# A change to a kernel

A Trainium2 kernel in raw Bass. Each change is traced through the code before it is run; then its result is given, and at the end why.

## The inputs

From the reference program:

~~~python
kernel_name = 'mk_sandwich_d1_jaxref_r8_1482c4'
_drawn_inputs = setup_inputs
def setup_inputs(seed: int=0):
    np.random.seed(seed)
    _w = jnp.asarray
    def _L0_attn_setup():
        import jax, jax.numpy as jnp
        import numpy as np
        B, N, E = (2, 256, 256)
        H, D = (16, 128)
        BASE = 10000.0
        def rope(t, offset=0):
            d = t.shape[-1]
            pos = jnp.arange(t.shape[1], dtype=jnp.float32) + offset
            inv = BASE ** (-jnp.arange(0, d, 2, dtype=jnp.float32) / d)
            ang = pos[:, None] * inv[None, :]
            cos = jnp.cos(ang)[None, :, None, :]
            sin = jnp.sin(ang)[None, :, None, :]
            t1, t2 = (t[..., :d // 2], t[..., d // 2:])
            return jnp.concatenate([t1 * cos - t2 * sin, t2 * cos + t1 * sin], axis=-1)
        key = jax.random.key(seed)
        ks = jax.random.split(key, 6)
        s = lambda k, shape, fan: jax.random.normal(k, shape, jnp.float32) / np.sqrt(fan)
        return {'x': jax.random.normal(ks[0], (B, N, E), jnp.float32), 'Wq': s(ks[1], (H * D, E), E), 'Wkv': s(ks[2], (2 * D, E), E), 'Wkvh': s(ks[3], (2 * H, E), E), 'Wg': s(ks[4], (2 * H, E), E), 'Wout': s(ks[5], (E, H * D), H * D)}
    _L0_attn_in = _L0_attn_setup()
    def _L0_ffn_setup():
        import jax, jax.numpy as jnp
        import numpy as np
        GROUP_SIZE = 64
        def ternary_quant(w_fp32, g=GROUP_SIZE):
            w = w_fp32.astype(jnp.bfloat16)
            w_g = w.reshape(-1, g)
            scale = jnp.clip(jnp.mean(jnp.abs(w_g), axis=-1, keepdims=True), 1e-08, None)
            q = jnp.clip(jnp.round(w_g / scale), -1, 1)
            w_hat = (q * scale).reshape(w.shape)
            return w + jax.lax.stop_gradient(w_hat - w)
        def rms_norm(x):
            eps = jnp.finfo(x.dtype).eps.astype(jnp.float32)
            xf = x.astype(jnp.float32)
            inv = jax.lax.rsqrt(jnp.mean(xf * xf, axis=-1, keepdims=True) + eps)
            return (xf * inv).astype(x.dtype)
        key = jax.random.key(seed)
        k1, k2, k3 = jax.random.split(key, 3)
        B, S, D = (2, 256, 256)
        H = 4 * D
        x = jax.random.normal(k1, (B, S, D), dtype=jnp.float32).astype(jnp.bfloat16)
        w_gate_up = jax.random.normal(k2, (2 * H, D), dtype=jnp.float32) * 0.02
        w_proj = jax.random.normal(k3, (D, H), dtype=jnp.float32) * 0.02
        return {'x': x, 'w_gate_up': w_gate_up, 'w_proj': w_proj}
    _L0_ffn_in = _L0_ffn_setup()
    _d = {'L0_attn_x': _L0_attn_in['x'], 'L0_attn_Wq': _L0_attn_in['Wq'], 'L0_attn_Wkv': _L0_attn_in['Wkv'], 'L0_attn_Wkvh': _L0_attn_in['Wkvh'], 'L0_attn_Wg': _L0_attn_in['Wg'], 'L0_attn_Wout': _L0_attn_in['Wout'], 'L0_ffn_w_gate_up': _L0_ffn_in['w_gate_up'], 'L0_ffn_w_proj': _L0_ffn_in['w_proj']}
    _x0 = _d['L0_attn_x']
    _d['L0_attn_x'] = jax.random.normal(jax.random.fold_in(jax.random.key(seed), 1), (16, 256, 256), dtype=_x0.dtype)
    del _x0
    return _d
def setup_inputs(seed=0):
    import zlib
    import numpy as np
    out = dict(_drawn_inputs(seed))
    spreads = {}
    factors = {}
    for name, (base, spread) in spreads.items():
        noise = np.random.default_rng([zlib.crc32(name.encode()), seed]).standard_normal(out[name].shape)
        drawn = base * np.exp(spread * noise) if base else spread * noise
        out[name] = jnp.asarray(drawn.astype(out[name].dtype))
    for name, factor in factors.items():
        out[name] = (out[name] * factor).astype(out[name].dtype)
    return out
~~~

## The kernel

This version passes the check below. Parts that the changes do not touch are left out, as marked.

~~~python
from contextlib import ExitStack
import numpy as np
import concourse.bass as bass
from concourse import mybir
F32 = mybir.dt.float32
F32R = mybir.dt.float32r
BF16 = mybir.dt.bfloat16
ACT = mybir.ActivationFunctionType
ALU = mybir.AluOpType
AX = mybir.AxisListType
P = 128
BATCH, N, E = 16, 256, 256
H, D = 16, 128
FF = 4 * E
# ... lines 15 to 22 left out
PAIRS = H // HP
# ... lines 24 to 27 left out
LAG = dict(project=0, cos=0, swap=0, key=0, rope=1, score=1, softmax=2, turn=3, value=4, out=5)
DRAIN = LAG["out"] + 3
VH_STEP = 1
FRONT = dict(turn=0, split=0, split_lo=1, keys=1, gates=2, gates_one=2, key_swap=2, key_cos=3, key_sin=3, key_rope=4,
             decay_a=3, decay_b=4, coef=5, weigh=5, sum=5, store=6, made=5, taken=5, turned=6, values_hi=7, values_lo=7, vh=7)
AHEAD = dict(stats_a=3, stats_b=4, invert=5, norm_a=6, norm_b=7)
FIRST = dict(stats_a=0, stats_b=0, invert=0, norm_a=1, norm_b=1, turn=2, split=2, split_lo=3, keys=3, gates=4,
             gates_one=4, key_swap=4, key_cos=5, key_sin=5, key_rope=6, decay_a=5, decay_b=6, coef=6, weigh=6, sum=6,
# ... lines 36 to 47 left out
ROUND = 2 * PAIRS
ROWS_STEP = 1
KH_LEAD = 2
PLACE_DVE = {PAIRS - 6: 0, PAIRS - 4: 1, PAIRS - 2: 2, PAIRS: 3}
PLACE_POOL = {PAIRS: 4, PAIRS + 1: 5}
def sandwich_kernel(nc, x, wq, wkv, wkvh, wg, wout, wgu, wproj, rope, out):
    ctx = ExitStack()
    with ctx:
# ... lines 56 to 60 left out
        wq_hi = sb("wq_hi", [P, ET, H, D], F32R)
        wq_lo = sb("wq_lo", [P, ET, H, D], F32R)
# ... lines 63 to 66 left out
        wo_hi = sb("wo_hi", [P, H, E], F32R)
        wo_lo = sb("wo_lo", [P, H, E], F32R)
        tables = sb("tables", [P, 4, N])
        ident = sb("ident", [P, P])
# ... lines 71 to 80 left out
        vh_col = [sb(f"vh_col{i}", [P, NT, 2 * H]) for i in range(2)]
# ... lines 82 to 99 left out
        q_rot = [carve(HP, N) for _ in range(2)]
        q_cos = [carve(HP, N) for _ in range(2)]
        q_swap = [carve(HP, N) for _ in range(2)]
        kh_all = [carve(HP, N) for _ in range(4)]
# ... lines 104 to 107 left out
        T = [carve(HP, 3 * P) for _ in range(2)]
        k_head = [carve(HP, N) for _ in range(2)]
# ... lines 110 to 112 left out
        gate_e = carve(N)
# ... lines 114 to 116 left out
        kv_cum = [carve(N) for _ in range(2)]
# ... lines 118 to 120 left out
        w_words = [carve(FF // 2) for _ in range(4)]
        w_bf, w_signs, w_other, w_tern = (a.bitcast(BF16) for a in w_words)
        keys_at = used[0]
        keys = [carve(N) for _ in range(2)][::-1]
# ... lines 125 to 130 left out
        QF = 4
        stage_q0 = spare[:, 0:QF * E].rearrange("p (h e) -> p h e", e=E)
        used[0] = w_stage_at
        stage_q1 = carve(H - QF, E)
# ... lines 135 to 140 left out
        w_final = [carve(FF // 2) for _ in range(CHUNKS)]
# ... lines 142 to 145 left out
        hid = [carve(FT, N) for _ in range(2)]
        x2n = [carve(NT, E) for _ in range(2)]
        assert used[0] <= y_at
        used[0] = T_at
        sig = [carve(FC * N) for _ in range(2)]
        zn = [carve(NT, E) for _ in range(2)]
# ... lines 152 to 183 left out
        kh_dram = nc.dram_tensor("kh_rows", [BATCH, H, N], F32, kind="Internal").ap()
        psum = ctx.enter_context(nc.psum_tensor("psum", [P, 8, 512], F32))
        bank = [psum[:, i, :] for i in range(8)]
        Q_BANK, O_BANK, Y_BANK, F_BANK = bank[0], bank[5], bank[6], bank[7]
        S_BANK, PT_BANK = bank[1:3], bank[3:5]
# ... lines 189 to 195 left out
        w_turned, w_hi_done, w_lo_done = sem("w_turned"), sem("w_hi_done"), sem("w_lo_done")
# ... lines 197 to 199 left out
        kg_ready, k_swapped, k_cos_done, k_sin_done, k_ready = (
            sem(k) for k in ("kg_ready", "k_swapped", "k_cos_done", "k_sin_done", "k_ready"))
        gate_exp, gate_one, decay_done, coef_done, kvw_done, cum_done = (
            sem(k) for k in ("gate_exp", "gate_one", "decay_done", "coef_done", "kvw_done", "cum_done"))
# ... lines 204 to 211 left out
        q_ready, q_swapped, q_cosined, q_sined, q_roped = (
            sem(k) for k in ("q_ready", "q_swapped", "q_cosined", "q_sined", "q_roped"))
# ... lines 214 to 219 left out
        wt_rows, wt_in, wt_stored, wt_back = (sem(f"wt_{k}") for k in ("rows", "in", "stored", "back"))
# ... lines 221 to 265 left out
        def chunks_done(c0, of=1):
# ... lines 267 to 289 left out
            for s in range(FDRAIN):
                step(BATCH, s)
        def x2_rows(u, i):
            return x2n[i] if u else xn
        def place_at(g0, s, where):
            if isinstance(g0, int) and g0 + s >= STEPS - PAIRS:
                return where.get(g0 + s - (STEPS - PAIRS))
        def x_tiles(g0):
            return x_batch(g0, NT * E // PAIRS)
# ... lines 299 to 307 stand in the diff
        turns += [(("o", 2 * i), wo_hi, wo_lo) for i in range(H // 2)]
        turns = [(*a, b, max([i + 1 for i in range(n) if turn_banks[i] == b], default=0))
                 for n, (a, b) in enumerate(zip(turns, turn_banks))]
        def turn_target(what, w):
            if what == "kv":
                return w[:, :, :], lambda b: b.rearrange("p (k c) -> p k c", k=ET)
            if what == "hg":
                return w[:, :, 0:4 * H], lambda b: b[:, 0:ET * 4 * H].rearrange("p (k c) -> p k c", k=ET)
            kind, h = what
# ... lines 317 to 319 left out
        def is_first(g0, s):
            return isinstance(g0, int) and g0 + s == 0
        def later_turns(g0, s):
            if isinstance(g0, int) and g0 == 0 and s + 1 < len(LATER_STEPS):
                return range(LATER_STEPS[s], LATER_STEPS[s + 1])
            return ()
        @block.sync
        def _(sp):
# ... lines 328 to 331 left out
            sp.dma_start(stage_hg[0:2 * H, :], wkvh).then_inc(w_in["hg"], 16)
            sp.dma_start(stage_hg[2 * H:4 * H, :], wg).then_inc(w_in["hg"], 16)
            q_rows = wq.rearrange("(t p) e -> p t e", p=P)
            sp.dma_start(stage_q0, q_rows[:, 0:QF, :]).then_inc(w_in["q0"], 16)
            sp.dma_start(tables[:, :, :], rope).then_inc(tables_in, 16)
            sp.dma_start(X[:, NT:2 * NT, :], tile_rows[:, NT:2 * NT, :]).then_inc(x_second, 16)
            sp.dma_start(stage_q1, q_rows[:, QF:H, :]).then_inc(w_in["q1"], 16)
# ... lines 339 to 345 left out
            def store_kh(c0, par):
                row = kh_flat[bass.ds(address(c0 * (H * N // PAIRS)), H * N)]
                sp.wait_ge(cum_done, c0 + PAIRS)
                sp.dma_start(row.rearrange("(h n) -> h n", n=N), kv_cum[par][0:H, :]).then_inc(kh_stored, 16)
            def spread_kh(g0, p):
                g = g0 + p
                if isinstance(g, int) and not g < STEPS:
                    return
                row = kh_flat[bass.ds(address(g * (H * N // PAIRS)), HP * N)]
                at_least(sp, k_scaled, g - 3)
                if p % PAIRS == 0:
                    sp.wait_ge(kh_stored, g * (16 // PAIRS) + 16)
                elif is_first(g, -1):
                    sp.wait_ge(kh_stored, 16)
                sp.dma_start(kh_all[p % 4], row.rearrange("(h n) -> h n", n=N).partition_broadcast(P))\
                  .then_inc(kh_in[p % 4], 16)
            def batch(g0, par, steps):
                for s in range(steps):
                    if isinstance(g0, int) and g0 == STEPS - PAIRS and s == 0:
                        sp.wait_ge(wt_in, 16 + 16 * CHUNKS)
                        sp.wait_ge(wt_stored, 16 + 16 * CHUNKS)
                        for c in range(CHUNKS):
                            sp.dma_start(w_final[c], tern_dram[c]).then_inc(wt_back, 16)
# ... lines 369 to 375 stand in the diff
                        if c < CHUNKS - ET:
                            o = o.rearrange("p (t e) -> p t e", e=E)
                        sp.dma_start(o, i_).then_inc(wt_rows, 16)
                    if isinstance(g0, int) and g0 == 0 and s == PAIRS - 1:
                        sp.wait_ge(w_turned, len(turns))
                        sp.dma_start(w_stage.rearrange("p (t e) -> p t e", e=E), gu_rows[0]).then_inc(wt_in, 16)
                        sp.dma_start(X[:, half:TILES, :], tile_rows[:, half:TILES, :]).then_inc(x_rest, 16)
                    c0 = chunk_at(g0, s, "next_load")
                    if c0 is not None:
                        rows = rows_flat[bass.ds(address(c0 * (P * FF // ROUND) + P * FF // 2), P * FF)]
                        sp.wait_ge(wt_rows, 16 * CHUNKS)
                        sp.dma_start(w_stage, rows.rearrange("(p f) -> p f", f=FF)).then_inc(wt_in, 16)
                    c0 = chunk_at(g0, s, "store_chunk")
                    if c0 is not None:
                        rows = tern_flat[bass.ds(address(c0 * (P * FF // 2 // ROUND) - P * FF // 4), P * FF // 2)]
# ... lines 391 to 397 stand in the diff
            out_rows = out.rearrange("b (t p) e -> p (b t) e", p=P)
            with sp.Fori(0, BATCH - 3, 2) as u:
                for i in range(2):
                    rows = out_rows[:, bass.ds(address((u + i) * NT), NT), :]
                    sp.wait_ge(res_done, u + i + 1)
                    sp.dma_start(rows, res[i]).then_inc(stored[i], 16)
            sp.wait_ge(res_done, BATCH - 1)
            sp.dma_start(out_rows[:, TILES - 2 * NT:TILES - NT, :], res[0]).then_inc(stored[0], 16)
# ... lines 406 to 411 left out
        def _(pool):
            nc.gpsimd.memset(minus_half[:, :], -0.5).then_inc(zeroed, 1)
            nc.gpsimd.memset(ident[:, :], 0.0).then_inc(zeroed, 1)
# ... lines 415 to 419 left out
            for m in (ident, ident_bf):
# ... lines 421 to 425 left out
            def invert_x(c0):
# ... lines 427 to 430 left out
                nc.gpsimd.tensor_tensor(ln1_minus, ln1_agg[:, :, 0], minus_one, ALU.mult).then_inc(ln1_neg, PAIRS)
# ... lines 432 to 435 left out
                nc.gpsimd.tensor_tensor(ln1_bias, ln1_minus, ln1_rstd, ALU.mult).then_inc(ln1_biased, PAIRS)
            def key_sin(c0):
                pool.wait_ge(k_swapped, c0 + PAIRS)
                nc.gpsimd.tensor_tensor(k_swap, k_swap, sink, ALU.mult).then_inc(k_sin_done, PAIRS)
            def key_rope(c0, par):
                pool.wait_ge(k_sin_done, c0 + PAIRS)
                pool.wait_ge(k_cos_done, c0 + PAIRS)
                at_least(pool, k_scaled, c0 - PAIRS)
                nc.gpsimd.tensor_tensor(keys[par], k_cos, k_swap, ALU.add).then_inc(k_ready, PAIRS)
            def invert_y(c0):
# ... lines 446 to 448 left out
                nc.gpsimd.tensor_tensor(ln2_minus, ln2_agg[:, :, 0], minus_one, ALU.mult).then_inc(ln2_neg, PAIRS)
# ... lines 450 to 453 left out
                nc.gpsimd.tensor_tensor(ln2_bias, ln2_minus, ln2_rstd, ALU.mult).then_inc(ln2_biased, PAIRS)
# ... lines 455 to 458 left out
            def queries_sin(g0, s):
                at = pair_at(g0, s, LAG["rope"])
                if at:
                    g, p, _ = at
                    swap, spread = q_swap[p % 2], sinq.unsqueeze(1).to_broadcast([P, HP, N])
                    pool.wait_ge(q_swapped, g + 1)
                    nc.gpsimd.tensor_tensor(swap, swap, spread, ALU.mult).then_inc(q_sined, 1)
            def queries_add(g0, s):
                at = pair_at(g0, s, LAG["rope"])
                if at:
                    g, p, _ = at
                    pool.wait_ge(q_sined, g + 1)
                    pool.wait_ge(q_cosined, g + 1)
                    at_least(pool, s_ready, (g - 2) * HP + HP)
                    nc.gpsimd.tensor_tensor(q_rot[p % 2], q_cos[p % 2], q_swap[p % 2], ALU.add).then_inc(q_roped, 1)
            def scale_keys(g0, par, s):
                at = pair_at(g0, s, LAG["key"])
                if at:
                    g, p, _ = at
# ... lines 478 to 481 left out
                    nc.gpsimd.tensor_tensor(k_head[p % 2], keys[par].unsqueeze(1).to_broadcast([P, HP, N]), kh_all[p % 4],
                                            ALU.mult).then_inc(k_scaled, 1)
            def normalise(g0, s):
                at = pair_at(g0, s, LAG["softmax"])
                if at:
                    g, p, _ = at
# ... lines 488 to 490 left out
                    nc.gpsimd.tensor_tensor(tb, tb, r.unsqueeze(3).to_broadcast([P, HP, 3, P]), ALU.mult).then_inc(p_ready, 1)
            def weights_scale(g0, s):
                c0 = chunk_at(g0, s, "scale")
                if c0 is not None:
                    pool.wait_ge(wt_summed, chunks_done(c0))
                    nc.gpsimd.tensor_scalar(w_scale, w_sums, 1.0 / GROUP, 1e-8, ALU.mult, ALU.max).then_inc(wt_scaled, ROUND)
                    nc.gpsimd.tensor_scalar(w_half, w_sums, 0.5 / GROUP, 0.5e-8, ALU.mult, ALU.max)\
                        .then_inc(wt_scaled, ROUND)
                    nc.gpsimd.tensor_scalar(w_below, w_sums, -0.5 / GROUP, -0.5e-8, ALU.mult, ALU.min)\
# ... lines 500 to 505 left out
            def invert_x2(u):
# ... lines 507 to 510 left out
                nc.gpsimd.tensor_tensor(x2_minus, x2_agg[:, :, 0], minus_one, ALU.mult).then_inc(x2_neg, 1)
# ... lines 512 to 515 left out
                nc.gpsimd.tensor_tensor(x2_bias, x2_minus, x2_rstd, ALU.mult).then_inc(x2_biased, 1)
            def invert_z(u, i):
# ... lines 518 to 521 left out
                nc.gpsimd.tensor_tensor(z_minus, z_agg[:, :, 0], minus_one, ALU.mult).then_inc(z_neg, 1)
# ... lines 523 to 526 left out
                nc.gpsimd.tensor_tensor(z_bias, z_minus, z_rstd, ALU.mult).then_inc(z_biased, 1)
# ... lines 528 to 539 left out
            def step(u0, s):
# ... lines 541 to 549 left out
                at = unit_at(u0, s, FLAG["out"])
                if at and not last_unit(at[0]):
                    add_x(*at)
                at = unit_at(u0, s, FLAG["z"])
                if at:
                    invert_z(*at)
                at = unit_at(u0, s, FLAG["up"])
                if at:
                    split_hidden(*at, 2)
# ... lines 559 to 565 stand in the diff
                    scale_keys(g0, par, s)
                    c0 = front_at(g0, s, "invert")
                    if c0 is not None:
                        invert_x(c0)
                    c0 = tail_at(g0, s, "invert")
                    if c0 is not None:
                        invert_y(c0)
                    c0 = front_at(g0, s, "key_sin")
                    if c0 is not None:
                        key_sin(c0)
                    c0 = front_at(g0, s, "key_rope")
                    if c0 is not None:
                        key_rope(c0, 1 - par)
                    c0 = tail_at(g0, s, "add")
                    if c0 is not None:
                        residual(c0)
                    weights_scale(g0, s)
                    place_down(g0, s)
                    if first_unit_at(g0, s, "invert"):
                        invert_x2(0)
                    early_unit_step(g0, s, step)
# ... lines 587 to 595 stand in the diff
        def _(pe):
            def three_passes(o, pairs_hi_lo, start=True, stop=True, skip=False):
                passes = [ab for ah, al, bh, bl in pairs_hi_lo for ab in ((ah, bh), (ah, bl), (al, bh))]
                for i, (a, b) in enumerate(passes):
# ... lines 600 to 605 stand in the diff
                at_least(pe, w_lo_done, left)
                came = ("q0" if what[1] < QF else "q1") if kind == "q" else kind
                pe.wait_ge(w_in[came], 32 if kind == "hg" else 16)
                b = bank[b]
                if kind == "kv":
                    blocks = [(b[:, (k * 2 + t) * P:(k * 2 + t + 1) * P], stage_kv[:, t, k * P:(k + 1) * P])
                              for k in range(ET) for t in range(2)]
                elif kind == "hg":
                    blocks = [(b[:, k * 4 * H:(k + 1) * 4 * H], stage_hg[0:4 * H, k * P:(k + 1) * P]) for k in range(ET)]
                elif kind == "q":
                    stage, first = (stage_q0, what[1]) if what[1] < QF else (stage_q1, what[1] - QF)
                    blocks = [(b[:, (k * 2 + j) * P:(k * 2 + j + 1) * P], stage[:, first + j, k * P:(k + 1) * P])
                              for k in range(ET) for j in range(2)]
                else:
                    blocks = [(b[:, (j * ET + t) * P:(j * ET + t + 1) * P],
                               stage_o[:, t, (what[1] + j) * D:(what[1] + j + 1) * D])
                              for j in range(2) for t in range(ET)]
                for o, i_ in blocks:
                    n = i_.shape[0]
                    last = nc.tensor.transpose(o, i_, ident[0:n, 0:n])
                last.then_inc(w_turned, 1)
            def turn_x(c0, par):
                at_least(pe, vh_copied, c0)
                if c0 == 0:
                    for t in range(NT):
                        pe.wait_ge(ln1_done, (t + 1) * (PAIRS // NT))
                        for k in range(ET):
                            last = nc.tensor.transpose(FIRST_BANK[:, k * N + t * P:k * N + (t + 1) * P],
                                                       xn[:, t, k * P:(k + 1) * P], ident[:, :])
# ... lines 635 to 639 left out
                for k in range(ET):
                    for t in range(NT):
                        last = nc.tensor.transpose(F_BANK[:, k * N + t * P:k * N + (t + 1) * P],
                                                   xn[:, t, k * P:(k + 1) * P], ident[:, :])
                last.then_inc(xt_turned, PAIRS)
            def project_keys(c0, par):
                pe.wait_ge(xt_lo_done, c0 + PAIRS)
                xs = [(xt_hi[par][:, k, :], xt_lo[par][:, k, :]) for k in range(ET)]
                three_passes(F_BANK[:, 0:N], [(wkv_hi[:, k, 0:D], wkv_lo[:, k, 0:D], *xs[k]) for k in range(ET)])
                three_passes(F_BANK[:, N:2 * N], [(whg_hi[:, k, :], whg_lo[:, k, :], *xs[k]) for k in range(ET)])\
                    .then_inc(kg_ready, PAIRS)
            def first_keys():
                halves = ((F_BANK[:, 0:N], wkv_hi, wkv_lo, slice(0, D)), (F_BANK[:, N:2 * N], whg_hi, whg_lo, slice(0, P)))
                pe.wait_ge(w_lo_done, 2)
# ... lines 654 to 660 left out
                for o, hi, _, c in halves:
# ... lines 662 to 665 left out
            def project_values(c0, par):
                if c0 > 0:
                    pe.wait_ge(cum_done, c0 + PAIRS)
                b = F_BANK if c0 else FIRST_BANK
# ... lines 670 to 674 left out
            def make_values(c0, par):
                pe.wait_ge(cum_done, c0 + PAIRS)
                three_passes(F_BANK[:, 0:N], [(wkv_hi[:, k, D:2 * D], wkv_lo[:, k, D:2 * D], xt_hi[par][:, k, :],
                                               xt_lo[par][:, k, :]) for k in range(ET)]).then_inc(v_made, PAIRS)
            def turn_values(c0, par):
                pe.wait_ge(v_taken, c0 - PAIRS)
                for t in range(NT):
                    last = nc.tensor.transpose(F_BANK[:, N + t * 2 * H:N + (t + 1) * 2 * H],
                                               kv_cum[par][0:2 * H, t * P:(t + 1) * P], ident[0:2 * H, 0:2 * H])
                last.then_inc(vh_turned, PAIRS)
                for t in range(NT):
                    last = nc.tensor.transpose(F_BANK[:, t * D:(t + 1) * D], v_flat[:, t * P:(t + 1) * P], ident[:, :])
                last.then_inc(v_ready, PAIRS)
            def turn_vh(c0, par):
                pe.wait_ge(cum_done, c0 + PAIRS)
                pe.wait_ge(v_lo_done, c0 + PAIRS)
                for t in range(NT):
                    last = nc.tensor.transpose(F_BANK[:, t * 2 * H:(t + 1) * 2 * H], kv_cum[par][0:2 * H, t * P:(t + 1) * P],
                                               ident[0:2 * H, 0:2 * H])
                last.then_inc(vh_turned, PAIRS)
            def spread_first():
                pe.wait_ge(cum_done, PAIRS)
                for j in range(HP):
                    last = nc.tensor.matmul(S_BANK[0][:, j * N:(j + 1) * N], ident[0:2 * H, j:j + 1].to_broadcast([2 * H, P]),
                                            kv_cum[0][0:2 * H, :], start=True, stop=True, skip_group_check=True)
                last.then_inc(kh_spread, 1)
            def project(g0, par, s):
                at = pair_at(g0, s, LAG["project"])
                if at:
                    g, p, _ = at
                    if p == 0:
                        pe.wait_ge(xt_lo_done, g0 + PAIRS)
                    if g0 == 0:
                        pe.wait_ge(w_lo_done, 3 + p)
                    at_least(pe, q_swapped, g)
                    for j in range(HP):
                        h = p * HP + j
                        last = three_passes(Q_BANK[:, j * N:(j + 1) * N],
                                            [(wq_hi[:, k, h, :], wq_lo[:, k, h, :], xt_hi[par][:, k, :],
                                              xt_lo[par][:, k, :]) for k in range(ET)])
                    last.then_inc(q_ready, 1)
            def score(g0, par, s):
                at = pair_at(g0, s, LAG["score"])
                if at:
                    g, p, _ = at
# ... lines 720 to 722 left out
                    if is_first(g0, g):
                        pe.wait_ge(v_lo_done, PAIRS)
                    for j in range(HP):
                        sj = S_BANK[j]
# ... lines 727 to 731 left out
            def turn(g0, par, s):
                at = pair_at(g0, s, LAG["turn"])
                if at:
                    g, p, _ = at
                    tb = T[p % 2]
                    if isinstance(g0, int) and g == 0:
                        pe.wait_ge(w_lo_done, max(last_turn[3], last_turn[4]))
                    pe.wait_ge(p_ready, g + 1)
                    for j in range(HP):
                        b = PT_BANK[j]
                        at_least(pe, pt_lo_done, head_count(g - 1, j))
                        nc.tensor.transpose(b[:, 0:P], tb[:, j, 2 * P:3 * P], ident[:, :])
                        nc.tensor.transpose(b[:, P:2 * P], tb[:, j, 0:P], ident[:, :])
                        nc.tensor.transpose(b[:, 2 * P:3 * P], tb[:, j, P:2 * P], ident[:, :]).then_inc(pt_ready, 1)
            def value(g0, par, s):
                at = pair_at(g0, s, LAG["value"])
                if at:
# ... lines 749 to 753 left out
                    if isinstance(g0, int) and g == 0:
                        pe.wait_ge(w_lo_done, last_turn[5])
# ... lines 756 to 760 left out
            def project_out(g0, par, s):
                at = pair_at(g0, s, LAG["out"])
                if at:
# ... lines 764 to 767 left out
                    if isinstance(g0, int) and g < H // HP:
                        pe.wait_ge(w_lo_done, len(turns))
# ... lines 770 to 778 left out
            def weights_turn(g0, s):
                c0 = chunk_at(g0, s, "turn")
                if c0 is not None:
                    b = F_BANK.bitcast(BF16)
# ... lines 783 to 787 left out
            def up(u, i, c):
                if c == 0:
                    pe.wait_ge(x2_lo_done, u + 1)
                if u == 0 and c == 0:
                    pe.wait_ge(q_swapped, STEPS)
# ... lines 793 to 808 left out
            def turn_x2(u, i):
# ... lines 810 to 813 left out
                for k in range(ET):
                    for t in range(NT):
                        last = nc.tensor.transpose(F_BANK[:, k * N + t * P:k * N + (t + 1) * P],
                                                   x2_rows(u, i)[:, t, k * P:(k + 1) * P], ident[:, :])
# ... lines 818 to 843 left out
            def step(u0, s):
# ... lines 845 to 856 left out
                        sum_tiles(u, i, range(FC))
                at = unit_at(u0, s, FLAG["up"])
                if at:
                    up(*at, 2)
                at = unit_at(u0, s, FLAG["turn"])
                if at and at[0] > 0:
                    turn_x2(*at)
                at = unit_at(u0, s, FLAG["up"])
                if at:
# ... lines 866 to 875 stand in the diff
                    if c0 is not None:
                        turn_vh(c0, 1 - par)
                    c0 = front_at(g0, s, "keys")
                    if c0 is not None:
                        project_keys(c0, 1 - par)
                    weights_turn(g0, s)
# ... lines 882 to 890 stand in the diff
                        turn_x(c0, 1 - par)
                    c0 = front_at(g0, s, "values")
                    if c0 is not None:
                        project_values(c0, 1 - par)
                    c0 = front_at(g0, s, "made")
                    if c0 is not None:
                        make_values(c0, 1 - par)
                    c0 = front_at(g0, s, "turned")
                    if c0 is not None:
                        turn_values(c0, 1 - par)
                    if first_unit_at(g0, s, "turn"):
                        turn_x2(0, 0)
                    project_out(g0, par, s)
                    if first_unit_at(g0, s, "up"):
# ... lines 905 to 912 stand in the diff
            over_batches(pe, batch)
            over_units(pe, step)
        @block.scalar
        def _(act):
            def weight_hi(i):
                what, hi, _, b, _ = turns[i]
                o, view = turn_target(what, hi)
                act.wait_ge(w_turned, i + 1)
                nc.scalar.activation(o, view(bank[b]), ACT.Copy).then_inc(w_hi_done, 1)
# ... lines 922 to 934 left out
            def split_x(c0, par):
                act.wait_ge(xt_turned, c0 + PAIRS)
                at_least(act, q_ready, c0 - PAIRS)
                nc.scalar.activation(xt_hi[par][:, :, :].rearrange("p k n -> p (k n)"), F_BANK if c0 else FIRST_BANK, ACT.Copy)\
                    .then_inc(xt_hi_done, PAIRS)
            def swap_keys(c0):
                act.wait_ge(gate_one, c0 + PAIRS)
                at_least(act, k_ready, c0)
                nc.scalar.activation(k_swap[0:D // 2, :], F_BANK[D // 2:D, 0:N], ACT.Copy).then_inc(k_swapped, PAIRS // 2)
                nc.scalar.activation(k_swap[D // 2:D, :], F_BANK[0:D // 2, 0:N], ACT.Copy).then_inc(k_swapped, PAIRS // 2)
            def gates(c0):
                act.wait_ge(kg_ready, c0 + PAIRS)
                nc.scalar.activation(F_BANK[2 * H:4 * H, N:2 * N], F_BANK[2 * H:4 * H, N:2 * N], ACT.Exp, scale=-1.0)\
                    .then_inc(gate_exp, PAIRS)
            def copy_first():
                act.wait_ge(kh_spread, 1)
                nc.scalar.activation(kh_all[0].rearrange("p h n -> p (h n)"), S_BANK[0], ACT.Copy).then_inc(kh_in[0], 16)
            def values_hi(c0, par):
                act.wait_ge(v_ready, c0 + PAIRS)
                at_least(act, o_ready, c0 - PAIRS)
                nc.scalar.activation(vals_hi[par][:, :, :].rearrange("p t d -> p (t d)"),
                                     (F_BANK if c0 else FIRST_BANK)[:, 0:N], ACT.Copy)\
                    .then_inc(v_hi_done, PAIRS)
            def take_values(c0):
                act.wait_ge(v_made, c0 - PAIRS)
                at_least(act, v_ready, c0)
                nc.scalar.activation(v_flat, F_BANK[:, 0:N], ACT.Copy).then_inc(v_taken, PAIRS)
# ... lines 962 to 965 left out
            def swap(g0, s):
                at = pair_at(g0, s, LAG["swap"])
                if at:
                    g, p, _ = at
# ... lines 970 to 973 left out
                    nc.scalar.activation(flat[0:half, :], Q_BANK[half:D, :], ACT.Copy)
                    nc.scalar.activation(flat[half:D, :], Q_BANK[0:half, :], ACT.Copy).then_inc(q_swapped, 1)
            def exponent(g0, s):
                at = pair_at(g0, s, LAG["softmax"])
                if at:
                    g, p, _ = at
# ... lines 980 to 988 left out
            def split_pt(g0, par, s):
                at = pair_at(g0, s, LAG["turn"])
                if at:
# ... lines 992 to 996 left out
                    for j in range(HP):
                        h, b = H + p * HP + j, PT_BANK[j]
# ... lines 999 to 1002 left out
            def split_o(g0, s):
                at = pair_at(g0, s, LAG["value"])
                if at:
                    g, p, _ = at
# ... lines 1007 to 1015 left out
            def weights_copy(g0, s):
                c0 = chunk_at(g0, s, "copy")
                if c0 is not None:
                    act.wait_ge(wt_turned, chunks_done(c0))
                    nc.scalar.activation(w_turned_bf.bitcast(BF16), F_BANK.bitcast(BF16), ACT.Copy).then_inc(wt_copied, ROUND)
# ... lines 1021 to 1051 left out
            def split_x2(u, i):
# ... lines 1053 to 1056 left out
                nc.scalar.activation(x2_hi[i][:, :, :].rearrange("p k n -> p (k n)"), F_BANK, ACT.Copy)\
# ... lines 1058 to 1087 left out
            def batch(g0, par, steps):
                for s in range(steps):
# ... lines 1090 to 1094 left out
                    c0 = tail_at(g0, s, "copy")
                    if c0 is not None:
                        copy_y(c0)
                    c0 = front_at(g0, s, "values_hi")
                    if c0 is not None:
                        values_hi(c0, 1 - par)
                    if g0 < STEPS:
                        split_o(g0, s)
                    split_pt(g0, par, s)
# ... lines 1104 to 1109 stand in the diff
                    c0 = front_at(g0, s, "key_swap")
                    if c0 is not None:
                        swap_keys(c0)
                    for t, stage in enumerate(("norm_a", "norm_b")):
                        c0 = tail_at(g0, s, stage)
                        if c0 is not None:
                            norm_y(c0, (t,))
                        c0 = front_at(g0, s, stage)
                        if c0 is not None:
# ... lines 1119 to 1122 left out
                    weights_cast(g0, s)
                    if first_unit_at(g0, s, "norm"):
                        norm_x2(0, 0)
                    if first_unit_at(g0, s, "split"):
                        split_x2(0, 0)
                    if first_unit_at(g0, s, "up"):
                        activate(0, 0, 0)
                    early_unit_step(g0, s, step)
# ... lines 1131 to 1138 stand in the diff
            weight_hi(0)
            norm_x(0, range(NT))
            weight_hi(1)
            split_x(0, 0)
            weight_hi(2)
            gates(0)
            swap_keys(0)
            over_batches(act, batch)
            over_units(act, step)
        @block.vector
        def _(dve):
            nc.vector.memset(whg_hi[:, :, 4 * H:P].bitcast(F32), 0.0).then_inc(ln2_done, PAIRS)
            nc.vector.memset(whg_lo[:, :, 4 * H:P].bitcast(F32), 0.0).then_inc(x1_done, PAIRS)
            nc.vector.memset(ones[:, :], 1.0).then_inc(wt_copied, ROUND)
            nc.vector.memset(gate_mark, 0.0).then_inc(wt_stored, 16)
            def weight_lo(i):
                what, hi, lo, b, _ = turns[i]
                o, view = turn_target(what, lo)
                dve.wait_ge(w_hi_done, i + 1)
                nc.vector.tensor_tensor(o, view(bank[b]), turn_target(what, hi)[0].bitcast(F32), ALU.subtract)\
                    .then_inc(w_lo_done, 1)
# ... lines 1160 to 1171 left out
            def split_x(c0, par):
                dve.wait_ge(xt_hi_done, c0 + PAIRS)
                nc.vector.tensor_tensor(xt_lo[par][:, :, :].rearrange("p k n -> p (k n)"), F_BANK if c0 else FIRST_BANK,
                                        xt_hi[par][:, :, :].rearrange("p k n -> p (k n)").bitcast(F32), ALU.subtract)\
                    .then_inc(xt_lo_done, PAIRS)
            rows = slice(0, 2 * H)
            def keys_cos(c0):
                dve.wait_ge(k_swapped, c0 + PAIRS)
                dve.wait_ge(gate_exp, c0 + PAIRS)
                at_least(dve, k_ready, c0)
                nc.vector.tensor_tensor(k_cos, F_BANK[:, 0:N], cosk, ALU.mult).then_inc(k_cos_done, PAIRS)
            def gates_one(c0):
                dve.wait_ge(gate_exp, c0 + PAIRS)
# ... lines 1185 to 1202 stand in the diff
                    .then_inc(kvw_done, PAIRS)
            def sum_kv(c0, par):
                dve.wait_ge(kvw_done, c0 + PAIRS)
                at_least(dve, kh_stored, c0 * (16 // PAIRS) - 16)
                nc.vector.tensor_tensor_scan(kv_cum[par][rows, :], ones[rows, :].to_broadcast([2 * H, N]), F_BANK[rows, N:2 * N],
                                             0.0, ALU.mult, ALU.add)\
                    .then_inc(cum_done, PAIRS)
            def values_lo(c0, par):
                dve.wait_ge(v_hi_done, c0 + PAIRS)
                nc.vector.tensor_tensor(vals_lo[par][:, :, :].rearrange("p t d -> p (t d)"), (F_BANK if c0 else FIRST_BANK)[:, 0:N],
                                        vals_hi[par][:, :, :].rearrange("p t d -> p (t d)").bitcast(F32), ALU.subtract)\
                    .then_inc(v_lo_done, PAIRS)
            def copy_vh(c0, par):
# ... lines 1216 to 1219 left out
                nc.vector.tensor_copy(vh_col[par][:, :, :].rearrange("p t h -> p (t h)"), F_BANK[:, first:first + NT * 2 * H])\
# ... lines 1221 to 1229 left out
            def queries_cos(g0, s):
                at = pair_at(g0, s, LAG["cos"])
                if at:
                    g, p, _ = at
                    dve.wait_ge(q_ready, g + 1)
                    at_least(dve, q_roped, g - 1)
                    nc.vector.tensor_tensor(q_cos[p % 2], heads(Q_BANK, N), cosq.unsqueeze(1).to_broadcast([P, HP, N]),
                                            ALU.mult).then_inc(q_cosined, 1)
            def maxima(g0, s, j):
                at = pair_at(g0, s, LAG["score"])
                if at:
                    g, p, _ = at
# ... lines 1242 to 1246 left out
                    nc.vector.tensor_tensor_reduce(tb[:, j, 0:2 * P], S_BANK[j][:, 0:2 * P], mask[:, :], -1.0, -MASKED,
                                                   ALU.add, ALU.min, nmax[p % 4][:, 2 * j:2 * j + 1])
                    nc.vector.tensor_tensor_reduce(tb[:, j, 2 * P:3 * P], S_BANK[j][:, 2 * P:3 * P], mask[:, P:2 * P], -1.0,
                                                   -MASKED, ALU.add, ALU.min, nmax[p % 4][:, 2 * j + 1:2 * j + 2])\
                        .then_inc(s_max, 1)
            def invert_sums(g0, s):
                at = pair_at(g0, s, LAG["softmax"])
                if at:
                    g, p, _ = at
                    dve.wait_ge(p_exp, head_count(g, HP - 1))
                    nc.vector.reciprocal(heads(rinv[p % 4], 2), rsum[p % 4].unsqueeze(2).to_broadcast([P, 2 * HP, 2]))\
                        .then_inc(p_inv, 1)
            def split_pt(g0, par, s, j):
                at = pair_at(g0, s, LAG["turn"])
                if at:
                    g, p, back = at
                    vh, h, b = vh_col[par ^ back], H + p * HP + j, PT_BANK[j]
                    dve.wait_ge(pt_hi_done, head_count(g, j))
                    at_least(dve, o_ready, g - 1)
                    for t, (o, i) in enumerate(((slice(j * N, (j + 1) * N), slice(0, N)),
                                                (slice(HP * N + j * P, HP * N + (j + 1) * P), slice(N, N + P)))):
                        last = nc.vector.scalar_tensor_tensor(pt_lo[p % 2][:, o], b[:, i], vh[:, t, h:h + 1],
                                                              pt_hi[p % 2][:, o].bitcast(F32), ALU.mult, ALU.subtract)
                    last.then_inc(pt_lo_done, 1)
            def split_o(g0, s):
                at = pair_at(g0, s, LAG["value"])
                if at:
                    g, p, _ = at
# ... lines 1275 to 1304 left out
            def weights_sign(g0, s):
                c0 = chunk_at(g0, s, "sign")
                if c0 is not None:
                    dve.wait_ge(wt_decided, chunks_done(c0))
                    nc.vector.tensor_tensor(heads(w_signs, GROUP), heads(w_signs, GROUP), spread_groups(w_scale), ALU.mult)\
# ... lines 1310 to 1328 left out
            def multiply(u, i, c):
# ... lines 1330 to 1334 left out
                nc.vector.tensor_tensor(hid[i][:, tiles, :].rearrange("p f n -> p (f n)"), sig[c % 2], bank[c % 2 * 2 + 1],
                                        ALU.mult).then_inc(h_ready, 1)
# ... lines 1337 to 1352 left out
            def sum_floor(u, i):
                dve.wait_ge(sum_ready, u + 1)
                at_least(dve, z_eps, u - 1)
                nc.vector.tensor_scalar(z_floor[i], O_BANK[:, 0:NT], LN_EPS / FF, LN_EPS * RMS_EPS, ALU.mult, ALU.add)\
# ... lines 1357 to 1375 left out
            def split_x2(u, i):
                dve.wait_ge(x2_hi_done, u + 1)
                nc.vector.tensor_tensor(x2_lo[i][:, :, :].rearrange("p k n -> p (k n)"), F_BANK,
# ... lines 1379 to 1411 left out
            def batch(g0, par, steps):
                if isinstance(g0, int) and g0 == 0:
                    dve.wait_ge(x_second, 16)
                for s in range(steps):
# ... lines 1416 to 1424 left out
                    if c0 is not None:
                        keys_cos(c0)
                    for half, stage in enumerate(("decay_a", "decay_b")):
                        c0 = front_at(g0, s, stage)
                        if c0 is not None:
                            decays(c0, half)
# ... lines 1431 to 1467 left out
                    if not is_first(g0, s):
# ... lines 1469 to 1475 left out
                    if is_first(g0, s - VH_STEP):
# ... lines 1477 to 1480 left out
                    if is_first(g0, s):
                        values_lo(0, 0)
                        weight_lo(LATER)
                    elif is_first(g0, s - 1):
                        for i in range(LATER + 1, LATER_STEPS[2]):
                            weight_lo(i)
                    else:
                        for i in later_turns(g0, s):
# ... lines 1489 to 1491 left out
                        multiply(0, 0, 0)
                    early_unit_step(g0, s, step)
            dve.wait_ge(x_first, 16)
            stats_x(0, range(NT))
            gather_x(0)
            weight_lo(0)
            weight_lo(1)
            split_x(0, 0)
# ... lines 1500 to 1512 stand in the diff
def rope_tables():
    d = np.arange(0, D, 2, dtype=np.float32)
    inv = (ROPE_BASE ** (-d.astype(np.float64) / D)).astype(np.float32)
    ang = (np.arange(N, dtype=np.float32)[None, :] * inv[:, None]).astype(np.float64)
    cos, sin = np.cos(ang), np.sin(ang)
    c, s = np.concatenate([cos, cos]), np.concatenate([-sin, sin])
    return np.stack([c, s, c / np.sqrt(D), s / np.sqrt(D)], axis=1).astype(np.float32)
_INS = ["L0_attn_x", "L0_attn_Wq", "L0_attn_Wkv", "L0_attn_Wkvh", "L0_attn_Wg", "L0_attn_Wout", "L0_ffn_w_gate_up",
# ... lines 1521 to 1531 left out
~~~

## The check

Each version is built for the chip and then run in the instruction-level simulator with its race detector on. The run must end, and the outputs must be finite and agree with the reference within bounds. A version can fail by a data race, a semaphore race, a deadlock, NaN or inf, wrong values, a read of memory that it has not written, or a refusal by the build. The simulator fills memory that was never written with NaN and refuses most reads of bytes that still belong to an earlier tile.

## Change 1, to the kernel above

~~~diff
--- before.py
+++ after.py
@@ -299,9 +299,10 @@
         def x_batch(u, size=NT * E):
             flat = X[:, :, :].rearrange("p t e -> p (t e)")
             return flat[:, bass.ds(u * size, NT * E)].rearrange("p (t e) -> p t e", e=E)
-        turn_banks = (0, 1, 3, 4, 5, 6, 3, 4, 5, 6, 3, 4, 5, 6, 5, 6, 5, 6)
-        LATER, LATER_STEPS = 2 + QF // 2, (4, 7, 11, 14, 17, 18)
+        turn_banks = (0, 1, 3, 4, 5, 6, 3, 4, 5, 6, 3, 4, 5, 6, 3, 5, 6, 6)
+        LATER, LATER_STEPS = 2 + QF // 2, (4, 7, 11, 15, 17, 18)
         FIRST_BANK = S_BANK[1]
+        IDLE_BANK = F_BANK
         last_turn = {b: max(i for i, other in enumerate(turn_banks) if other == b) + 1 for b in turn_banks}
         turns = [("kv", wkv_hi, wkv_lo), ("hg", whg_hi, whg_lo)]
         turns += [(("q", 2 * i), wq_hi, wq_lo) for i in range(H // 2)]
@@ -369,7 +370,8 @@
                     c0 = front_at(g0, s, "store")
                     if c0 is not None:
                         store_kh(c0, 1 - par)
-                    spread_kh(g0, s + KH_LEAD)
+                    if not is_first(g0, s) and not is_first(g0, s - 1):
+                        spread_kh(g0, s + KH_LEAD)
                     if isinstance(g0, int) and g0 == 0 and s >= ROWS_STEP and s < ROWS_STEP + CHUNKS:
                         c = min(1 + s - ROWS_STEP, CHUNKS - 1)
                         o, i_ = rows_dram[1 + s - ROWS_STEP], pr_rows[c - (CHUNKS - ET)] if c >= CHUNKS - ET else gu_rows[c]
@@ -391,7 +393,7 @@
                         sp.wait_ge(wt_copied, chunks_done(c0) + ROUND)
                         sp.dma_start(rows.rearrange("(p f) -> p f", f=FF // 2), w_turned_bf).then_inc(wt_stored, 16)
             store_kh(0, 0)
-            for p in range(1, KH_LEAD):
+            for p in range(1, KH_LEAD + 2):
                 spread_kh(0, p)
             sp.dma_start(X[:, 2 * NT:half, :], tile_rows[:, 2 * NT:half, :]).then_inc(x_half, 16)
             over_batches(sp, batch)
@@ -559,7 +561,10 @@
                     split_hidden(*at, 3)
             def batch(g0, par, steps):
                 for s in range(steps):
-                    if not is_first(g0, s - 1):
+                    if is_first(g0, s - 1) or is_first(g0, s - 2):
+                        queries_sin(g0, s + 1)
+                        queries_add(g0, s + 1)
+                    elif not is_first(g0, s - 3):
                         queries_sin(g0, s)
                         queries_add(g0, s)
                     normalise(g0, s)
@@ -587,9 +592,9 @@
             invert_x(0)
             pool.wait_ge(tables_in, 16)
             key_sin(0)
-            key_rope(0, 0)
             queries_sin(0, LAG["rope"])
             queries_add(0, LAG["rope"])
+            key_rope(0, 0)
             over_batches(pool, batch)
             over_units(pool, step)
         @block.tensor
@@ -600,6 +605,9 @@
                     last = nc.tensor.matmul(o, a, b, start=start and i == 0, stop=stop and i == len(passes) - 1,
                                             skip_group_check=skip)
                 return last
+            def keep_busy(count):
+                for _ in range(count):
+                    nc.tensor.transpose(IDLE_BANK[:, 0:P], ident[:, :], ident[:, :])
             def turn_weight(i):
                 what, _, _, b, left = turns[i]
                 kind = what if isinstance(what, str) else what[0]
@@ -866,10 +874,16 @@
                     up(*at, 3)
             def batch(g0, par, steps):
                 for s in range(steps):
+                    if is_first(g0, s - 3):
+                        project(g0, par, s)
                     turn(g0, par, s)
                     value(g0, par, s)
-                    project(g0, par, s)
+                    if not is_first(g0, s - 3):
+                        project(g0, par, s)
                     score(g0, par, s)
+                    if is_first(g0, s - 3):
+                        for i in later_turns(g0, s):
+                            turn_weight(i)
                     if is_first(g0, s - VH_STEP):
                         turn_vh(0, 0)
                     c0 = front_at(g0, s, "vh_late")
@@ -882,9 +896,11 @@
                     if is_first(g0, s):
                         turn_weight(3)
                         project_values(0, 0)
-                    for i in later_turns(g0, s):
-                        turn_weight(i)
+                    if not is_first(g0, s - 3):
+                        for i in later_turns(g0, s):
+                            turn_weight(i)
                     if is_first(g0, s):
+                        keep_busy(12)
                         spread_first()
                     c0 = front_at(g0, s, "turn")
                     if c0 is not None:
@@ -905,8 +921,11 @@
                         up(0, 0, 0)
                     early_unit_step(g0, s, step)
             pe.wait_ge(consts, 3)
+            keep_busy(9)
             turn_weight(0)
+            keep_busy(2)
             turn_weight(1)
+            keep_busy(4)
             turn_x(0, 0)
             turn_weight(2)
             first_keys()
@@ -1104,6 +1123,9 @@
                     if g0 == STEPS:
                         split_o(g0, s)
                     swap(g0, s)
+                    if not is_first(g0, s) and not is_first(g0, s - 1):
+                        for i in later_turns(g0, s):
+                            weight_hi(i)
                     c0 = front_at(g0, s, "split")
                     if c0 is not None:
                         split_x(c0, 1 - par)
@@ -1131,8 +1153,9 @@
                     if is_first(g0, s):
                         weight_hi(3)
                         values_hi(0, 0)
-                    for i in later_turns(g0, s):
-                        weight_hi(i)
+                    if is_first(g0, s) or is_first(g0, s - 1):
+                        for i in later_turns(g0, s):
+                            weight_hi(i)
                     if is_first(g0, s):
                         copy_first()
                     weights_copy(g0, s)
@@ -1185,18 +1208,21 @@
                 at_least(dve, decay_done, c0)
                 nc.vector.tensor_scalar(gate_e[rows, :], F_BANK[2 * H:4 * H, N:2 * N], 1.0, None, ALU.add)\
                     .then_inc(gate_one, PAIRS)
+            def decay_rows(c0):
+                return F_BANK[2 * H:4 * H, N:2 * N] if c0 else S_BANK[0][2 * H:4 * H, 0:N]
             def decays(c0, half):
                 tokens = slice(half * P, (half + 1) * P)
                 dve.wait_ge(gate_one, c0 + PAIRS)
                 if half == 0:
-                    dve.wait_ge(k_swapped, c0 + PAIRS)
-                nc.vector.reciprocal(F_BANK[2 * H:4 * H, N:2 * N][:, tokens], gate_e[rows, tokens])\
-                    .then_inc(decay_done, PAIRS // 2)
+                    if c0 == 0:
+                        dve.wait_ge(w_lo_done, 2)
+                    else:
+                        dve.wait_ge(k_swapped, c0 + PAIRS)
+                nc.vector.reciprocal(decay_rows(c0)[:, tokens], gate_e[rows, tokens]).then_inc(decay_done, PAIRS // 2)
             def coefs(c0):
                 dve.wait_ge(decay_done, c0 + PAIRS)
                 nc.vector.tensor_tensor_scan(coef[rows, :], ones[2 * H:4 * H, :].to_broadcast([2 * H, N]),
-                                             F_BANK[2 * H:4 * H, N:2 * N], 1.0, ALU.mult, ALU.mult)\
-                    .then_inc(coef_done, PAIRS)
+                                             decay_rows(c0), 1.0, ALU.mult, ALU.mult).then_inc(coef_done, PAIRS)
             def weigh_kv(c0):
                 dve.wait_ge(coef_done, c0 + PAIRS)
                 nc.vector.tensor_tensor(F_BANK[rows, N + 1:2 * N], F_BANK[rows, N + 1:2 * N], coef[rows, 0:N - 1], ALU.mult)\
@@ -1500,13 +1526,13 @@
             weight_lo(2)
             gates_one(0)
             dve.wait_ge(tables_in, 16)
+            decays(0, 0)
             queries_cos(0, 0)
-            keys_cos(0)
-            decays(0, 0)
             decays(0, 1)
             coefs(0)
             weigh_kv(0)
             sum_kv(0, 0)
+            keys_cos(0)
             weight_lo(3)
             over_batches(dve, batch)
             over_units(dve, step)
~~~

### Trace

1. The hunks in order:
   - Constants: `turn_banks` and `LATER_STEPS` change, and `IDLE_BANK = F_BANK` (bank 7) is new.
   - SP: `spread_kh` for p=2 and p=3 moves from loop steps 0 and 1 to before the loop (`kh_all`, `kh_in`, `kh_stored`).
   - Pool loop: `queries_sin/add` run one step ahead at s=1 and s=2 and are skipped at s=3. Pool prologue: `key_rope(0, 0)` goes behind the first queries.
   - PE: `keep_busy` transposes `ident` into `IDLE_BANK[:, 0:P]` without an increment. At s=3 `project` goes first and the later turns follow `score`. `keep_busy(12)` is added before `spread_first`, and `keep_busy(9)`, `(2)` and `(4)` in the prologue.
   - ACT: from s=2 on, later `weight_hi` moves to after `swap`.
   - DVE: for batch 0 the decays go to `S_BANK[0][2H:4H, 0:N]` (bank 1) and wait on `w_lo_done` 2 instead of `k_swapped`.
   - DVE prologue: `decays(0, 0)` precedes `queries_cos`, and `keys_cos(0)` moves behind `sum_kv`.

2. Turn banks. `LATER` = 2 + 4//2 = 4. Steps 0 to 4 issue turns 4–6, 7–10, 11–14, 15–16 and 17. Each turn's `left` is the last earlier turn on its bank plus one: turn 6 on bank 3 needs 3, turn 14 on bank 3 needs 11, turn 15 on bank 5 needs 13, turn 16 on bank 6 needs 14, and turn 17 needs 17. PE `turn` for pair 0 at s=3 waits for `max(last_turn[3], last_turn[4])` = max(15, 12) = 15, and turns 0–14 are issued by s=2. `value` at s=4 waits for `last_turn[5]` = 16, and turn 15 is issued at s=3. Does ACT at s=2 wait for a turn that needs ACT later? `weight_hi(14)` needs `w_turned` 15, and turn 14 needs `w_lo_done` 11, which is turn 10 from s=1. No cycle appears.

3. Pool. At s=0 the `elif` branch asks for pair -1, so nothing is issued. The prologue issues g=0, s=1 issues g=1, s=2 issues g=2, s=3 issues none, and s=4 issues g=3. Each pair occurs once. `queries_add` for g=2 needs `s_ready` 2, which is pair 0's score at PE step 1. That score's scaled keys come from Pool step 0. `key_rope(0, 0)` now waits behind g=0's `q_swapped` and `q_cosined`. Those need `project` at PE step 0, which needs `w_lo_done` 3, and `weight_lo(2)` precedes `queries_cos` on DVE. This closes.

4. SP. Before the loop p = 1, 2, 3 are issued. Steps 0 and 1 would have issued 2 and 3 and now skip them, and step 2 issues 4. `k_scaled` targets are g-3 ≤ 0 for the early ones. `store_kh(0, 0)` precedes, and p=1 waits for `kh_stored` 16 through `is_first(g, -1)` if g + (-1) == 0, so it is met before p=2 and p=3 on the same queue. The counts hold. The overlay of `kh_all[2]` and `kh_all[3]` is in left-out lines.

5. Decay rows. Bank 1 last held turn 1 ("hg"). `weight_lo(1)` is its last reader, and `dve.wait_ge(w_lo_done, 2)` orders both it and its ACT predecessor. `spread_first` overwrites bank 1 after `cum_done`, which follows `kvw_done` and `coef_done`, so `coefs` has finished reading. The PSUM write is fp32 by DVE and legal. This closes.

6. The removed `k_swapped` wait also stood before `weigh_kv`. Which ACT access to bank 7 did it order? `swap_keys(0)` reads `F_BANK[0:D // 2, 0:N]`, which covers partitions 0–63, after `gate_one`. `weigh_kv(0)` writes `F_BANK[rows, N+1:2*N]`, partitions 0–31 of the same bank, after only `coef_done`. Its chain is `gate_one`, the decays and `coefs`. `queries_cos` between them waits for `q_ready` 1, and the `project` behind that needs `w_lo_done` 3 and `xt_lo_done`, neither of which follows the swap. `keys_cos`, which does wait for `k_swapped`, now comes after `sum_kv`. So ACT may read and DVE write bank 7, quadrant 0, together. The Trainium skill's PSUM page calls two engines on one bank and quadrant a collision even at disjoint columns. This is an unordered pair.

7. `keep_busy` in the prologue. The first 15 transposes write bank 7 after `consts` 3. `first_keys` writes bank 7 later on PE itself, so the keys are written after them. `turn_x(0, 0)` uses `FIRST_BANK`, bank 2. No printed reader of bank 7 sits before `first_keys`. Operands are fp32 `ident`, 128 by 128, into 512 bytes per partition. This closes.

8. `keep_busy(12)` at s=0. Is bank 7 idle then? `first_keys` put keys into `F_BANK[:, 0:N]` and the gate projections into `F_BANK[:, N:2*N]`. Readers of columns 0:N are ACT `swap_keys(0)` and DVE `nc.vector.tensor_tensor(k_cos, F_BANK[:, 0:N], cosk, ALU.mult)`. The new transposes overwrite columns 0:128.

   What PE has waited for beforehand at s=0:
   - `project`: `xt_lo_done` and `w_lo_done` 3.
   - `turn_weight(3)`: `w_in["q0"]`, with `left` 0.
   - `project_values(0, 0)`: `if c0 > 0: pe.wait_ge(cum_done, ...)` is skipped, and its target is `FIRST_BANK`; its last lines are left out.
   - `turn_weight(4)` and `(5)`: `w_in["q1"]`, with `left` 0.
   - `turn_weight(6)`: `w_lo_done` 3.

   On DVE, `weight_lo(2)` makes the third `w_lo_done`. After it come `gates_one`, the decays, `queries_cos`, `coefs`, `weigh_kv`, `sum_kv` and `keys_cos`, and only then `weight_lo(3)` makes the fourth. A value of 3 therefore says nothing about `keys_cos`. The only nearby wait, `pe.wait_ge(cum_done, PAIRS)`, is inside `spread_first`, after `keep_busy`; even that would no longer cover `keys_cos`, which was moved behind `sum_kv`.

   Could the q1 load order it? `stage_q1` is issued by SP before `store_kh`, and the printed lines around it contain no wait on a key semaphore. Arriving late in time is not an order. In addition, `queries_cos` waits for `q_ready`, which PE raises only in this same step, so the DVE tail ending in `keys_cos` starts while PE is already heading for `keep_busy`.

   The write of `F_BANK[:, 0:P]` is thus unordered with the read in `keys_cos`, with `swap_keys`, and with `weigh_kv` and `sum_kv` in the same bank. If the writes win, `k_cos` holds identity values in its first 128 tokens.

9. Remaining place: ACT's moved `weight_hi` at s=2 and after keeps ascending turn order, and DVE keeps its own. Nothing further is found there.

10. Ranking: the plainest fault is step 8, same bytes written by PE and read by DVE and ACT with no semaphore between them. Step 6 is a bank conflict of the same class. Wrong keys would follow on schedules where PE overtakes; the missing order is present on every schedule. The forecast is a data race on bank 7 in the first batch.

Verdict before the run: it fails with a data race (chance of passing: 8 in 100).

### Result

The version failed with a data race.

~~~text
PsumBankConflict: PSUM bank conflict (core 0): PE WRITE(psum) and the earlier Activation READ(psum) both use PSUM bank 7, partitions 0-31, and nothing orders them: the earlier instruction is Activation instruction #9 and engine PE is only synchronized with Activation instructions through #6.
Prior Instruction I-12053 : ACT Activation out=[dt.float32@arena_set+992512:[[15360, 64], [1, 256]]] in=[dt.float32@psum_set+3584:[[4096, 64], [1, 256]], 0, 1, 0] func=ActivationFunctionType.Copy  update:S[k_swapped]+=4
Current Instruction I-2875 :  PE Matmult out=[dt.float32@psum_set+3584:[[4096, 128], [1, 128]]] in=[dt.float32@ident_set:[[128, 128], [1, 128]], dt.float32@ident_set:[[128, 128], [1, 128]]] start_tensor_calc=True stop_tensor_calc=True is_transpose=True tile_size=(128, 128) tile_position=(0, 0) 
~~~

## Trying a fix

Step 8 found it: `keep_busy(12)` writes bank 7 while Activation #9, the second copy in `swap_keys(0)`, reads it; `w_lo_done` 3 orders only through #6. Bank 1's partitions 0-31 are free before `spread_first`. Step 6's pair also needs `k_swapped` before `weigh_kv`.

~~~diff
--- before.py
+++ after.py
@@ -606,7 +606,7 @@
                                             skip_group_check=skip)
                 return last
-            def keep_busy(count):
+            def keep_busy(count, o=IDLE_BANK):
                 for _ in range(count):
-                    nc.tensor.transpose(IDLE_BANK[:, 0:P], ident[:, :], ident[:, :])
+                    nc.tensor.transpose(o[:, 0:P], ident[:, 0:o.shape[0]], ident[:, :])
             def turn_weight(i):
                 what, _, _, b, left = turns[i]
@@ -901,5 +901,5 @@
                             turn_weight(i)
                     if is_first(g0, s):
-                        keep_busy(12)
+                        keep_busy(12, S_BANK[0][0:2 * H, :])
                         spread_first()
                     c0 = front_at(g0, s, "turn")
@@ -1225,4 +1225,5 @@
                                              decay_rows(c0), 1.0, ALU.mult, ALU.mult).then_inc(coef_done, PAIRS)
             def weigh_kv(c0):
+                dve.wait_ge(k_swapped, c0 + PAIRS)
                 dve.wait_ge(coef_done, c0 + PAIRS)
                 nc.vector.tensor_tensor(F_BANK[rows, N + 1:2 * N], F_BANK[rows, N + 1:2 * N], coef[rows, 0:N - 1], ALU.mult)\
~~~

PE's wait for `w_lo_done` 3 covers bank 1's last readers of turn 1. The idle transposes then write partitions 0-31, while DVE's decay rows occupy 32-63, a different quadrant. The `k_swapped` wait closes no cycle, since `swap_keys` needs only `gate_one` there. The risks are a 32-partition transpose output that the build or detector treats more widely, and a fault in left-out lines, such as the early `spread_kh` loads. A pass is more likely than not. Chance of passing: 77 in 100.

The patched version passed the check.

The run confirms that the patched version as a whole passes; it was not run on a chip. The patch cures the fault by giving the twelve fillers an idle quadrant, so they need no wait beyond the `w_lo_done` 3 that PE already makes before them. Each filler now writes 32 partitions instead of 128. The `k_swapped` wait, not tested alone, closes step 6's pair; for later batches it repeats the wait in `decays`.

## Why change 1 failed

The deciding rule is the Trainium skill's PSUM page: two engines on one bank and quadrant must be ordered, and the hardware does not arbitrate. Before the change, PE's next write to bank 7 was `turn_vh(0, 0)` at s=1, behind `cum_done` and `v_lo_done`. The wait in `decays` kept `weigh_kv` behind `swap_keys`. A chip that overlaps the fillers with `swap_keys`, or `weigh_kv` with it, can raise `PSUM_COLLISION` and read wrong data. Fillers that write before the reads replace the keys even without an overlap. The changed version was not run on a chip.

The trace in hindsight. Step 8 decided it, naming `keep_busy(12)` against `swap_keys` on bank 7; the run reported that pair.

One consequence in step 8 is false: "`k_cos` holds identity values in its first 128 tokens". `keys_cos` multiplies by `cosk`, so those columns would hold identity times `cosk`.

Step 6 names a second fault that the message does not reach. In the patched version `weigh_kv` waits on `k_swapped`, which orders it. That pair alone was not run.

Step 4 leaves the `kh_all` overlay to left-out lines, and step 8 notes left-out lines in `project_values`. The turn and bank counts of step 2 recount correctly.

To carry over. When filler transposes are added to keep PE busy, list every access by another engine to the target PSUM bank and quadrants that could run beside them. Each must be ordered with the filler, directly or through a chain of waits. An access whose data the filler would overwrite must come first, so a wait before the filler has to cover it; a wait placed after the filler does not.
